# A change to a kernel

A Trainium2 kernel in Tile for eight cores. Each change is traced through the code before it is run; then its result is given, and at the end why.

## The reference

~~~python
import numpy as np
import jax
import jax.numpy as jnp
def _softmax(x, axis=-1):
    return jax.nn.softmax(x, axis=axis)
def _gelu(x):
    return jax.nn.gelu(x, approximate=True)
def _silu(x):
    return jax.nn.silu(x)
def _sigmoid(x):
    return jax.nn.sigmoid(x)
def _layernorm(x, axis=-1, eps=1e-05):
    m = jnp.mean(x, axis=axis, keepdims=True)
    v = jnp.var(x, axis=axis, keepdims=True)
    return (x - m) / jnp.sqrt(v + eps)
def _scatter_add(tgt, idx, src, axis=0):
    return tgt.at[idx].add(src)
def _segment_sum(src, seg, n):
    return jax.ops.segment_sum(src, seg, n)
kernel_name = 'mk_flamingo_gated_d1_seqx_r4_a04bdc'
def setup_float32(seed: int=0):
    np.random.seed(seed)
    _w = jnp.asarray
    def _rec_inputs():
        import jax
        import jax.numpy as jnp
        _rk = jax.random.key(0)
        x = -0.0002928 + 1 * jax.random.normal(jax.random.fold_in(_rk, 1), (16, 512, 256), jnp.float32)
        _lenS = 512 - jax.random.randint(jax.random.fold_in(_rk, 7), (16,), 0, max(1, 512 // 4) + 1, jnp.int32)
        _lenS2 = 1601 - jax.random.randint(jax.random.fold_in(_rk, 8), (16,), 0, max(1, 1601 // 4) + 1, jnp.int32)
        _ctx_1024P = jax.random.normal(jax.random.fold_in(_rk, 11), (16, 16, 256), jnp.float32)
        _ctx_1024c = jax.random.dirichlet(jax.random.fold_in(_rk, 511), 0.3 * jnp.ones((16,), jnp.float32), (16, 1601))
        _ctx_1024t = jnp.einsum('bsk,bkd->bsd', _ctx_1024c, _ctx_1024P)
        _ctx_1024t = _ctx_1024t * jax.lax.rsqrt(jnp.mean(jnp.square(_ctx_1024t)) + 1e-12) * 0.953939
        ctx_1024 = -0.000292821 + 1.00034 * (_ctx_1024t + 0.3 * jax.random.normal(jax.random.fold_in(_rk, 611), (16, 1601, 256), jnp.float32))
        _g = jax.random.normal(jax.random.fold_in(_rk, 9001), (2, 1), jnp.float32)
        _g = jnp.sign(_g) * jnp.maximum(jnp.abs(_g), 1.0) + (_g == 0) * 1.0
        g_xattn = _g[0]
        g_ffn = _g[1]
        return (x, ctx_1024, g_xattn, g_ffn)
    x, ctx_1024, g_xattn, g_ffn = _rec_inputs()
    def _L0_xattn_setup():
        import jax, jax.numpy as jnp
        import numpy as np
        HIDDEN = 256
        HEADS = 16
        HEAD_DIM = HIDDEN // HEADS
        SCALE = 1.0 / np.sqrt(HEAD_DIM).astype(np.float32)
        key = jax.random.key(0)
        ks = jax.random.split(key, 8)
        b, t = (2, 512)
        x = jax.random.normal(ks[0], (b, t, HIDDEN), dtype=jnp.float32)
        context = x
        s = 0.02
        Wq = jax.random.normal(ks[1], (HIDDEN, HIDDEN), dtype=jnp.float32) * s
        Wk = jax.random.normal(ks[2], (HIDDEN, HIDDEN), dtype=jnp.float32) * s
        Wv = jax.random.normal(ks[3], (HIDDEN, HIDDEN), dtype=jnp.float32) * s
        Wo = jax.random.normal(ks[4], (HIDDEN, HIDDEN), dtype=jnp.float32) * s
        bo = jnp.zeros((HIDDEN,), dtype=jnp.float32)
        return {'x': x, 'context': context, 'Wq': Wq, 'Wk': Wk, 'Wv': Wv, 'Wo': Wo, 'bo': bo}
    _L0_xattn_all = _L0_xattn_setup()
    _L0_xattn_in = {k: v for k, v in _L0_xattn_all.items() if k in ('Wq', 'Wk', 'Wv', 'Wo', 'bo')}
    del _L0_xattn_all
    def _L0_ffn_setup():
        import jax, jax.numpy as jnp
        import numpy as np
        CAPACITY = 2
        B, S, D, E, I = (4, 1024, 256, 8, 1024)
        key = jax.random.key(0)
        k0, k1, k2, k3, k4 = jax.random.split(key, 5)
        x = jax.random.normal(k0, (B, S, D), dtype=jnp.float32)
        gate_w = jax.random.normal(k1, (E, D), dtype=jnp.float32) * 0.006
        w_gate = jax.random.normal(k2, (E, I, D), dtype=jnp.float32) * (1.0 / np.sqrt(D))
        w_up = jax.random.normal(k3, (E, I, D), dtype=jnp.float32) * (1.0 / np.sqrt(D))
        w_down = jax.random.normal(k4, (E, D, I), dtype=jnp.float32) * (1.0 / np.sqrt(I))
        return {'x': x, 'gate_w': gate_w, 'w_gate': w_gate, 'w_up': w_up, 'w_down': w_down}
    _L0_ffn_all = _L0_ffn_setup()
    _L0_ffn_in = {k: v for k, v in _L0_ffn_all.items() if k in ('gate_w', 'w_gate', 'w_up', 'w_down')}
    del _L0_ffn_all
    return {'x': x, 'ctx_1024': ctx_1024, 'g_xattn': g_xattn, 'g_ffn': g_ffn, 'L0_xattn_Wq': _L0_xattn_in['Wq'], 'L0_xattn_Wk': _L0_xattn_in['Wk'], 'L0_xattn_Wv': _L0_xattn_in['Wv'], 'L0_xattn_Wo': _L0_xattn_in['Wo'], 'L0_xattn_bo': _L0_xattn_in['bo'], 'L0_ffn_gate_w': _L0_ffn_in['gate_w'], 'L0_ffn_w_gate': _L0_ffn_in['w_gate'], 'L0_ffn_w_up': _L0_ffn_in['w_up'], 'L0_ffn_w_down': _L0_ffn_in['w_down']}
def reference_float32(x, ctx_1024, g_xattn, g_ffn, L0_xattn_Wq, L0_xattn_Wk, L0_xattn_Wv, L0_xattn_Wo, L0_xattn_bo, L0_ffn_gate_w, L0_ffn_w_gate, L0_ffn_w_up, L0_ffn_w_down):
    import jax
    import jax.numpy as jnp
    def _L0_xattn_ref(x, context, Wq, Wk, Wv, Wo, bo):
        import jax, jax.numpy as jnp
        import numpy as np
        HIDDEN = 256
        HEADS = 16
        HEAD_DIM = HIDDEN // HEADS
        SCALE = 1.0 / np.sqrt(HEAD_DIM).astype(np.float32)
        b, t, c = x.shape
        kv_t = context.shape[1]
        q = x @ Wq.T
        k = context @ Wk.T
        v = context @ Wv.T
        q = q.reshape(b, t, HEADS, HEAD_DIM).transpose(0, 2, 1, 3)
        k = k.reshape(b, kv_t, HEADS, HEAD_DIM).transpose(0, 2, 1, 3)
        v = v.reshape(b, kv_t, HEADS, HEAD_DIM).transpose(0, 2, 1, 3)
        scores = jnp.einsum('bhqd,bhkd->bhqk', q, k) * SCALE
        causal = jnp.tril(jnp.ones((t, kv_t), dtype=bool))
        scores = jnp.where(causal[None, None, :, :], scores, -jnp.inf)
        probs = jax.nn.softmax(scores, axis=-1)
        y = jnp.einsum('bhqk,bhkd->bhqd', probs, v)
        y = y.transpose(0, 2, 1, 3).reshape(b, t, c)
        return y @ Wo.T + bo
    def _L0_ffn_ref(x, gate_w, w_gate, w_up, w_down):
        import jax, jax.numpy as jnp
        import numpy as np
        CAPACITY = 2
        B, S, D = x.shape
        E = gate_w.shape[0]
        k = S // E * CAPACITY
        logits = jnp.einsum('bsd,ed->bse', x, gate_w)
        affinity = jax.nn.softmax(logits, axis=-1)
        affinity = jnp.transpose(affinity, (0, 2, 1))
        gating, idx = jax.lax.top_k(affinity, k)
        bidx = jnp.arange(B)[:, None, None]
        x_in = x[bidx, idx]
        h = jax.nn.silu(jnp.einsum('bekd,eid->beki', x_in, w_gate)) * jnp.einsum('bekd,eid->beki', x_in, w_up)
        x_e = jnp.einsum('beki,edi->bekd', h, w_down)
        out = jnp.zeros_like(x).at[bidx, idx].add(gating[..., None] * x_e)
        return out
    x = x + jnp.tanh(g_xattn[0]) * _L0_xattn_ref(_layernorm(x, axis=-1), ctx_1024, L0_xattn_Wq, L0_xattn_Wk, L0_xattn_Wv, L0_xattn_Wo, L0_xattn_bo)
    x = x + jnp.tanh(g_ffn[0]) * _L0_ffn_ref(_layernorm(x, axis=-1), L0_ffn_gate_w, L0_ffn_w_gate, L0_ffn_w_up, L0_ffn_w_down)
    return x
_drawn_inputs = setup_float32
def setup_float32(seed=0):
    import zlib
    import numpy as np
    out = dict(_drawn_inputs(seed))
    spreads = {'L0_xattn_bo': (0.0, 0.1)}
    factors = {'L0_xattn_Wq': 8.0, 'L0_xattn_Wk': 8.0}
    for name, (base, spread) in spreads.items():
        noise = np.random.default_rng([zlib.crc32(name.encode()), seed]).standard_normal(out[name].shape)
        drawn = base * np.exp(spread * noise) if base else spread * noise
        out[name] = jnp.asarray(drawn.astype(out[name].dtype))
    for name, factor in factors.items():
        out[name] = (out[name] * factor).astype(out[name].dtype)
    return out
def setup_inputs():
    return {k: jnp.asarray(v).astype(jnp.bfloat16) for k, v in setup_float32(0).items()}
def reference(**inputs):
    out = reference_float32(**{k: v.astype(jnp.float32) for k, v in inputs.items()})
    return jax.tree.map(lambda v: v.astype(jnp.bfloat16), out)
~~~

## The kernel

This version passes the check below.

~~~python
from contextlib import ExitStack, nullcontext
from concourse import bass, mybir
BF = mybir.dt.bfloat16
F32 = mybir.dt.float32
I32 = mybir.dt.int32
OP = mybir.AluOpType
AF = mybir.ActivationFunctionType
AX = mybir.AxisListType
MESH = ("core_a", "core_b", "hbm")
NB = 2
NSUB = 32
SHIFT = 60.0
NEG = -1e30
def input_shard_spec():
    e = (MESH, None, None)
    return {
        "x": e,
        "ctx_1024": e,
        "L0_ffn_w_gate": e,
        "L0_ffn_w_up": e,
        "L0_ffn_w_down": e,
    }
class K:
    pass
def setup(tc, ins, k):
    nc = tc.nc
    V, A, G, PE = nc.vector, nc.scalar, nc.gpsimd, nc.tensor
    c = k.const
    pi = c.tile([128, 1], I32, name="pi")
    G.iota(pi[:], pattern=[[0, 1]], base=0, channel_multiplier=1)
    k.ones = c.tile([128, 128], BF, name="ones")
    G.memset(k.ones[:], 1.0)
    k.ident = c.tile([128, 128], BF, name="ident")
    G.affine_select(k.ident[:], k.ones[:], pattern=[[-1, 128]], compare_op=OP.is_equal, fill=0.0, base=0, channel_multiplier=1)
    warm = c.tile([128, 1], F32, name="warm")
    A.activation(warm[:], k.ones[:, 0:1], AF.Exp)
    k.x = [k.m2.tile([128, 4, 256], BF, name=f"x{b}", tag="x", bufs=2) for b in range(NB)]
    k.ctx = [k.m2.tile([128, 4, 256], BF, name=f"ctx{b}", tag="ctx", bufs=2) for b in range(NB)]
    k.nat = {w: k.m2.tile([128, 2, 256], BF, name=f"nat{w}", tag="nat", bufs=4) for w in ("Wq", "Wk", "Wv", "Wo")}
    gg = k.gg = c.tile([128, 2], BF, name="gg")
    natgw = k.natgw = c.tile([8, 256], BF, name="natgw")
    bo = k.bo = c.tile([1, 256], BF, name="bo")
    natg = k.natg = k.w4.tile([128, 8, 256], BF, name="natg", tag="S", bufs=4)
    natu = k.natu = k.w4.tile([128, 8, 256], BF, name="natu", tag="S", bufs=4)
    natd = k.natd = k.w4.tile([128, 2, 1024], BF, name="natd", tag="S", bufs=4)
    def rows(a):
        return a.rearrange("(t p) d -> p t d", p=128)
    nc.sync.dma_start(out=k.x[0][:, 0:2], in_=rows(ins["x"][0])[:, 0:2])
    nc.scalar.dma_start(out=k.nat["Wq"][:], in_=rows(ins["L0_xattn_Wq"][:]))
    nc.sync.dma_start(out=k.x[0][:, 2:4], in_=rows(ins["x"][0])[:, 2:4])
    nc.scalar.dma_start(out=k.nat["Wk"][:], in_=rows(ins["L0_xattn_Wk"][:]))
    nc.sync.dma_start(out=k.ctx[0][:], in_=rows(ins["ctx_1024"][0, 0:512, :]))
    nc.scalar.dma_start(out=k.nat["Wv"][:], in_=rows(ins["L0_xattn_Wv"][:]))
    nc.sync.dma_start(out=gg[:, 0:1], in_=ins["g_xattn"][:].partition_broadcast(128))
    nc.sync.dma_start(out=gg[:, 1:2], in_=ins["g_ffn"][:].partition_broadcast(128))
    nc.sync.dma_start(out=k.x[1][:], in_=rows(ins["x"][1]))
    nc.sync.dma_start(out=k.ctx[1][:], in_=rows(ins["ctx_1024"][1, 0:512, :]))
    nc.sync.dma_start(out=natg[:], in_=rows(ins["L0_ffn_w_gate"][0]))
    nc.sync.dma_start(out=natu[:], in_=rows(ins["L0_ffn_w_up"][0]))
    nc.sync.dma_start(out=natd[:], in_=ins["L0_ffn_w_down"][0].rearrange("(t p) i -> p t i", p=128))
    nc.sync.dma_start(out=k.nat["Wo"][:], in_=rows(ins["L0_xattn_Wo"][:]))
    nc.sync.dma_start(out=bo[:], in_=ins["L0_xattn_bo"][:].unsqueeze(0))
    nc.sync.dma_start(out=natgw[:], in_=ins["L0_ffn_gate_w"][:])
    k.wT = {}
    for w in ("Wq", "Wk"):
        k.wT[w] = k.sb.tile([128, 2, 512], BF, name=f"T{w}")
        G.memset(k.wT[w][:].rearrange("p a (h z) -> p a h z", z=32)[:, :, :, 16:32], 0.0)
    k.mhalf = c.tile([128, 4], F32, name="mhalf")
    G.memset(k.mhalf[:], -0.5)
    pg = c.tile([128, 4], I32, name="pg")
    V.tensor_scalar(pg[:, 0:1], pi[:], 31, None, op0=OP.bitwise_and)
    V.tensor_scalar(pg[:, 1:2], pi[:], 15, None, op0=OP.bitwise_and)
    V.tensor_scalar(pg[:, 2:3], pi[:], 4, None, op0=OP.logical_shift_right)
    V.tensor_scalar(pg[:, 3:4], pi[:], 5, None, op0=OP.logical_shift_right)
    pf = k.pf = c.tile([128, 4], F32, name="pf")
    V.tensor_copy(pf[:], pg[:])
    ksel2 = c.tile([128, 2], F32, name="ksel2")
    V.tensor_scalar(ksel2[:], pf[:, 0:1].broadcast_to([128, 2]), 17.0, None, op0=OP.is_equal)
    k.qbias = c.tile([128, 1], F32, name="qbias")
    V.tensor_scalar(k.qbias[:], ksel2[:, 0:1], -SHIFT, None, op0=OP.mult)
    k.ksel = c.tile([128, 1], F32, name="ksel")
    V.scalar_tensor_tensor(k.ksel[:], pf[:, 0:1], 16.0, ksel2[:, 0:1], op0=OP.is_equal, op1=OP.add)
    lows = c.tile([128, 1], F32, name="lows")
    V.tensor_scalar(lows[:], pf[:, 0:1], 16.0, None, op0=OP.is_lt)
    k.jblk = c.tile([128, 4], BF, name="jblk")
    for j in range(4):
        V.tensor_scalar(k.jblk[:, j : j + 1], pf[:, 3:4], float(j), lows[:, 0:1], op0=OP.is_equal, op1=OP.mult)
    k.nident = c.tile([128, 128], BF, name="nident")
    G.tensor_scalar(k.nident[:], k.ident[:], -1.0, None, op0=OP.mult)
    k.smask = c.tile([128, NSUB], BF, name="smask")
    G.memset(k.smask[:], 0.0)
    G.affine_select(k.smask[:], k.smask[:], pattern=[[-1, NSUB]], compare_op=OP.is_ge, fill=NEG, base=0, channel_multiplier=1)
    k.mp = [c.tile([128, 4, 4, 32], BF, name=f"mp{i}") for i in range(2)]
    for i in range(2):
        G.memset(k.mp[i][:], 0.0)
    k.vaug = [k.sb.tile([128, 4, 16, 17], BF, name=f"vaug{b}") for b in range(NB)]
    for b in range(NB):
        G.memset(k.vaug[b][:, :, :, 16:17], 1.0)
    k.ri = k.sb.tile([128, NB, 4, 4, 4], F32, name="ri")
def setup_late(tc, k):
    nc = tc.nc
    V, G = nc.vector, nc.gpsimd
    c = k.const
    k.tri = c.tile([128, 128], BF, name="tri")
    G.affine_select(k.tri[:], k.ones[:], pattern=[[1, 128]], compare_op=OP.is_gt, fill=0.0, base=0, channel_multiplier=-1)
    k.identf = c.tile([128, 128], F32, name="identf")
    G.tensor_copy(k.identf[:], k.ident[:])
    k.iotar = c.tile([128, 128], BF, name="iotar")
    G.iota(k.iotar[:], pattern=[[1, 128]], base=0, channel_multiplier=0, allow_small_or_imprecise_dtypes=True)
    pi = c.tile([128, 1], I32, name="pi2")
    G.iota(pi[:], pattern=[[0, 1]], base=0, channel_multiplier=1)
    k.iotap = c.tile([128, 1], F32, name="iotap")
    G.tensor_copy(k.iotap[:], pi[:])
    er = c.tile([128, 8], F32, name="er")
    G.iota(er[:], pattern=[[1, 8]], base=0, channel_multiplier=0, allow_small_or_imprecise_dtypes=True)
    sel = c.tile([128, 8], F32, name="sel")
    V.tensor_scalar(sel[:], er[:], k.pf[:, 2:3], None, op0=OP.is_equal)
    jn = c.tile([128, 1], F32, name="jn")
    V.tensor_scalar(jn[:], k.pf[:, 1:2], 0.0, None, op0=OP.is_gt)
    k.selj = c.tile([128, 8], BF, name="selj")
    V.tensor_scalar(k.selj[:], sel[:], jn[:, 0:1], None, op0=OP.mult)
    k.bd = c.tile([128, 8, 16], BF, name="bd")
    V.tensor_copy(k.bd[:], k.selj[:].unsqueeze(2).broadcast_to([128, 8, 16]))
    k.jw = c.tile([128, 6], F32, name="jw")
    for r in range(6):
        V.tensor_scalar(k.jw[:, r : r + 1], k.pf[:, 1:2], float(1 << (20 - 4 * r)), None, op0=OP.mult)
def weights(tc, k, which):
    nc = tc.nc
    for w in which:
        ps = k.mm.tile([128, 2, 256], BF, name="wps", tag="st")
        for ti in range(2):
            for to in range(2):
                nc.tensor.transpose(ps[:, ti, to * 128 : to * 128 + 128], k.nat[w][:, to, ti * 128 : ti * 128 + 128], k.ident[:])
        if w in ("Wq", "Wk"):
            tv = k.wT[w][:].rearrange("p a (h z) -> p a h z", z=32)
            nc.scalar.copy(tv[:, :, :, 0:16], ps[:].rearrange("p a (h d) -> p a h d", d=16))
        else:
            t = k.wT[w] = k.sb.tile([128, 2, 256], BF, name=f"T{w}")
            if w == "Wo":
                nc.vector.tensor_scalar(t[:], ps[:], k.tg[:, 0:1], None, op0=OP.mult)
            else:
                nc.vector.tensor_copy(t[:], ps[:])
def expert_weights(tc, k):
    nc = tc.nc
    k.evg = k.big.tile([128, 8, 2, 1024], BF, name="evg")
    k.evu = k.big.tile([128, 8, 2, 1024], BF, name="evu")
    k.evd = k.big.tile([128, 8, 8, 256], BF, name="evd")
    mine = []
    for n, nat in enumerate((k.natg, k.natu, k.natd)):
        m = k.w4.tile([128, 2048], BF, name=f"mine{n}", tag="S", bufs=4)
        for half in range(2):
            ps = k.mm.tile([128, 1024], BF, name="eps", tag=("yp", "rt")[half], bufs=1)
            for j in range(8):
                if n < 2:
                    src = nat[:, j, half * 128 : half * 128 + 128]
                else:
                    ic, dc = half * 4 + j // 2, j % 2
                    src = nat[:, dc, ic * 128 : ic * 128 + 128]
                nc.tensor.transpose(ps[:, j * 128 : j * 128 + 128], src, k.ident[:])
            (nc.vector.tensor_copy, nc.scalar.copy)[half](m[:, half * 1024 : half * 1024 + 1024], ps[:])
        mine.append(m)
    groups = [list(range(8))]
    dsts = (k.evg, k.evu, k.evd)
    flat = [d[:].rearrange("p e a b -> p e (a b)") for d in dsts]
    with tc.collective(replica_groups=groups, shared_outs=flat, sems=3) as cc:
        incs = []
        for n in range(3):
            incs.append(cc.remote_dma_broadcast_einops(flat[n], mine[n][:], remote_sem=cc.sems[n], repeat="R p f -> S p R f"))
        for n in range(3):
            cc.wait_inc(cc.sems[n], incs[n], acquire=[flat[n]])
def layernorm(tc, k, src, dst, E):
    nc = tc.nc
    V, G = nc.vector, nc.gpsimd
    st = k.small.tile([128, 4, 6], F32, name="st")
    mv = k.small.tile([128, 4, 2], F32, name="mv")
    for t in range(4):
        V.bn_stats(st[:, t, :], src[:, t, :])
        V.bn_aggr(mv[:, t, :], st[:, t, :])
    ve = k.small.tile([128, 4], F32, name="ve")
    V.tensor_scalar(ve[:], mv[:, :, 1], 1e-5, None, op0=OP.add)
    rs = k.small.tile([128, 4], F32, name="rs")
    G.tensor_tensor(rs[:], ve[:], k.mhalf[:], op=OP.pow)
    for t in range(4):
        E.tensor_scalar(dst[:, t, :], src[:, t, :], mv[:, t, 0:1], rs[:, t : t + 1], op0=OP.subtract, op1=OP.mult)
def transpose_tokens(tc, k, src, dst, copy, tag="st"):
    nc = tc.nc
    if tag == "sc":
        ps = k.sc.tile([128, 2, 512], BF, name="tps", tag="sc")
    else:
        ps = k.mm.tile([128, 2, 512], BF, name="tps", tag=tag, bufs={"st": 2, "rt": 1}[tag])
    for t in range(4):
        for dc in range(2):
            nc.tensor.transpose(ps[:, dc, t * 128 : t * 128 + 128], src[:, t, dc * 128 : dc * 128 + 128], k.ident[:])
    for dc in range(2):
        copy(dst[:, dc], ps[:, dc])
def project(tc, k, b, s):
    nc = tc.nc
    V, A, PE = nc.vector, nc.scalar, nc.tensor
    first = b == 0
    s.xT = k.m2.tile([128, 2, 512], BF, name="xT", tag="pj", bufs=4)
    s.cT = k.m2.tile([128, 2, 512], BF, name="cT", tag="pj", bufs=4)
    copy = A.copy if first else V.tensor_copy
    transpose_tokens(tc, k, s.xh, s.xT, copy, "sc" if first else "st")
    transpose_tokens(tc, k, k.ctx[b], s.cT, copy, "sc" if first else "st")
    s.q = k.w4.tile([128, 4, 512], BF, name="q", tag="w4")
    s.kT = k.w4.tile([128, 4, 512], BF, name="kT", tag="w4")
    s.kb = k.m2.tile([128, 4, 4, NSUB], BF, name="kb", tag="nat", bufs=4)
def project_k(tc, k, s, g, after, first=False):
    nc = tc.nc
    V, G, PE = nc.vector, nc.gpsimd, nc.tensor
    ps = k.sc.tile([128, 512], F32, name="kps", tag="sc") if first else k.mm.tile([128, 512], F32, name="kps", tag="st")
    with issue_after(tc, after):
        for dc in range(2):
            PE.matmul(ps[:], k.wT["Wk"][:, dc, g * 128 : g * 128 + 128], s.cT[:, dc, :], start=dc == 0, stop=dc == 1)
    V.tensor_scalar(s.kT[:, g, :], ps[:], k.ksel[:, 0:1], None, op0=OP.add)
    (V if first else G).tensor_tensor(
        s.kb[:, g],
        s.kT[:, g, 0:NSUB].unsqueeze(1).broadcast_to([128, 4, NSUB]),
        k.jblk[:].unsqueeze(2).broadcast_to([128, 4, NSUB]),
        op=OP.mult,
    )
def project_q(tc, k, s, g, after, first=False):
    nc = tc.nc
    PE = nc.tensor
    ps = k.sc.tile([128, 512], F32, name="qps", tag="sc") if first else k.mm.tile([128, 512], F32, name="qps", tag="st")
    with issue_after(tc, after):
        for dc in range(2):
            PE.matmul(ps[:], k.wT["Wq"][:, dc, g * 128 : g * 128 + 128], s.xT[:, dc, :], start=dc == 0, stop=dc == 1)
    if first:
        return nc.scalar.activation(s.q[:, g, :], ps[:], AF.Identity, bias=k.qbias[:, 0:1], scale=0.25)
    else:
        nc.vector.tensor_scalar(s.q[:, g, :], ps[:], 0.25, k.qbias[:, 0:1], op0=OP.mult, op1=OP.add)
def project_v(tc, k, b, s, after):
    nc = tc.nc
    V, PE = nc.vector, nc.tensor
    s.v = k.vaug[b]
    cT = s.cT
    for kp in range(2):
        ps = k.mm.tile([128, 2, 256], F32, name="vps", tag="st")
        with issue_after(tc, after):
            for k2 in range(2):
                kt = kp * 2 + k2
                for dc in range(2):
                    PE.matmul(ps[:, k2, :], cT[:, dc, kt * 128 : kt * 128 + 128], k.wT["Wv"][:, dc, :], start=dc == 0, stop=dc == 1)
        V.tensor_copy(s.v[:, kp * 2 : kp * 2 + 2, :, 0:16], ps[:].rearrange("p a (h d) -> p a h d", d=16))
def issue_after(tc, ins):
    return tc.issue_after(ins.ins) if ins is not None else nullcontext()
def stand_in(tc, k, s, g, after):
    nc = tc.nc
    V, PE = nc.vector, nc.tensor
    ps = k.mm.tile([128, 4, 4, NSUB], F32, name="mps", tag="st")
    last = None
    with issue_after(tc, after):
        for qt in range(4):
            with issue_after(tc, last):
                PE.matmul(ps[:, qt], s.q[:, g, qt * 128 : qt * 128 + 128], s.kb[:, g], start=True, stop=qt > 0)
            if qt == 0:
                last = PE.matmul(ps[:, 0], k.ident[:], k.smask[:].unsqueeze(1).broadcast_to([128, 4, NSUB]), start=False, stop=True)
    V.tensor_reduce(k.mp[g % 2][:, :, :, 16], ps[:], axis=AX.X, op=OP.max)
    return last
def lower(tc, k, s, g, after):
    nc = tc.nc
    V, PE = nc.vector, nc.tensor
    mp = k.mp[g % 2]
    mt = k.mm.tile([128, 512], F32, name="mt", tag="st")
    with issue_after(tc, after):
        for qt in range(4):
            PE.matmul(mt[:, qt * 128 : qt * 128 + 128], mp[:, qt].rearrange("p j z -> p (j z)"), k.nident[:], start=True, stop=True)
    return V.tensor_tensor(s.q[:, g, :], s.q[:, g, :], mt[:], op=OP.add)
KTS = ((0,), (1,), (2, 3))
LAG = 3
def scores(tc, k, b, s, g, jp, kts, mask=None):
    nc = tc.nc
    ps = k.sc.tile([128, 2, 512], F32, name="scps", tag="sc")
    n = sum(512 - 128 * kt for kt in kts)
    pt = k.pt.tile([128, 2, n], BF, name=f"pt{kts[0]}")
    last = None
    o = 0
    for kt in kts:
        w = 512 - 128 * kt
        for u in range(2):
            r = 32 * (2 * jp + u)
            with issue_after(tc, last if mask is not None else None):
                last = nc.tensor.matmul(
                    ps[:, u, o : o + w],
                    s.kT[r : r + 32, g, kt * 128 : kt * 128 + 128],
                    s.q[r : r + 32, g, kt * 128 : 512],
                    start=True,
                    stop=mask is None,
                )
            if mask is not None:
                with issue_after(tc, last):
                    last = nc.tensor.matmul(ps[:, u, o : o + 128], k.ident[:], mask, start=False, stop=True)
        o += w
    ex = nc.scalar.activation(pt[:], ps[:, :, 0:n], AF.Exp)
    o = 0
    for kt in kts:
        d = pt[:, :, o : o + 128]
        nc.gpsimd.affine_select(d, d, pattern=[[0, 2], [1, 128]], compare_op=OP.is_ge, fill=0.0, base=0, channel_multiplier=-1)
        o += 512 - 128 * kt
    return pt, last, ex
def values(tc, k, b, s, g, jp, kts, pt):
    nc = tc.nc
    V, PE = nc.vector, nc.tensor
    if jp == 0 and kts[0] == 0:
        s.ypt = k.mm.tile([128, 512], F32, name="yps", tag="yp", bufs=1)
    yp = s.ypt[:, 0:272].rearrange("p (a b c) -> p a b c", a=4, b=4)
    o = 0
    for kt in kts:
        for u in range(2):
            j = 2 * jp + u
            for qt in range(kt, 4):
                p = o + (qt - kt) * 128
                begin = kt == 0 and j == 0 and qt == 0
                with issue_after(tc, None if begin else s.begin):
                    mm = PE.matmul(yp[:, qt, j, :], pt[:, u, p : p + 128], s.v[:, kt, 4 * g + j, :], start=begin, stop=kt == qt, skip_group_check=True)
                if begin:
                    s.begin = mm
        o += 512 - 128 * kt
    if jp == 1 and kts[0] == 2:
        y4 = s.y[:].rearrange("p t (g j d) -> p t g j d", g=4, j=4)
        ri = k.ri[:, b, g]
        V.reciprocal(ri, yp[:, :, :, 16])
        V.tensor_tensor(y4[:, :, g], yp[:, :, :, 0:16], ri.unsqueeze(3).broadcast_to([128, 4, 4, 16]), op=OP.mult)
def attention(tc, k, s, batches, startup, hooks, behind):
    chunks = [(b, g, jp, kts) for b in batches for g in range(4) for jp in range(2) for kts in KTS]
    groups = [(b, g) for b in batches for g in range(4)]
    for b in batches:
        s[b].y = k.m2.tile([128, 4, 256], BF, name="y", tag="y", bufs=2)
    pts = []
    s0 = s[batches[0]]
    ex = project_q(tc, k, s0, 0, None, True)
    project_k(tc, k, s0, 0, None, True)
    last = stand_in(tc, k, s0, 0, None)
    low = lower(tc, k, s0, 0, None)
    startup(last, low, ex)
    start, work = behind
    ex = None
    for c in range(len(chunks) + LAG):
        if c in hooks:
            with issue_after(tc, last), issue_after(tc, low), issue_after(tc, ex):
                hooks[c]()
        if c < len(chunks):
            b, g, jp, kts = chunks[c]
            pt, last, ex = scores(tc, k, b, s[b], g, jp, kts)
            pts.append(pt)
        if c == 0:
            project_v(tc, k, batches[0], s0, last)
            project_k(tc, k, s0, 1, last)
            project_q(tc, k, s0, 1, last)
        for d in (LAG + 1, LAG):
            if c >= d and ((c - d) % 6 == 0) == (d > LAG):
                b, g, jp, kts = chunks[c - d]
                with issue_after(tc, last if c < len(chunks) else None):
                    values(tc, k, b, s[b], g, jp, kts, pts[c - d])
        G = c // 6
        if G + 1 < len(groups):
            b, g = groups[G + 1]
            if c % 6 == 1:
                stand_in(tc, k, s[b], g, last)
            if c % 6 == 3:
                low = lower(tc, k, s[b], g, last)
        if G + 2 < len(groups):
            b, g = groups[G + 2]
            if c % 6 == 2:
                project_k(tc, k, s[b], g, last)
            if c % 6 == 4:
                project_q(tc, k, s[b], g, last)
                if g == 0:
                    project_v(tc, k, b, s[b], last)
        if c >= start:
            with issue_after(tc, last):
                next(work, None)
                next(work, None)
    for _ in work:
        pass
def denominators_bad(tc, k):
    nc = tc.nc
    V = nc.vector
    ri = k.ri[:].rearrange("p b g t j -> p (b g t j)")
    lo = k.small.tile([128, 128], BF, name="rlo", bufs=1)
    V.tensor_scalar(lo[:], ri, 1e-30, None, op0=OP.is_ge)
    ok = k.small.tile([128, 128], BF, name="rok", bufs=1)
    V.scalar_tensor_tensor(ok[:], ri, 1e30, lo[:], op0=OP.is_le, op1=OP.mult)
    ps = k.mm.tile([1, 128], F32, name="okps", tag="rt", bufs=1)
    nc.tensor.matmul(ps[:], k.ones[:, 0:1], ok[:], start=True, stop=True)
    n = k.small.tile([1, 1], F32, name="okn", bufs=1)
    V.tensor_reduce(n[:], ps[:], axis=AX.X, op=OP.add)
    bad = k.small.tile([1, 1], I32, name="bad", bufs=1)
    V.tensor_scalar(bad[:], n[:], 16384.0, None, op0=OP.is_le)
    return nc.values_load(bad[0:1, 0:1], min_val=0, max_val=1, skip_runtime_bounds_check_because="a comparison's result is 0 or 1")
def exact_attention(tc, k, ins, b, s):
    nc = tc.nc
    V, G, PE = nc.vector, nc.gpsimd, nc.tensor
    k.x[b] = k.m2.tile([128, 4, 256], BF, name="xa", tag="x", bufs=2)
    nc.sync.dma_start(out=k.x[b][:], in_=ins["x"][b].rearrange("(t p) d -> p t d", p=128))
    k.ctx[b] = k.m2.tile([128, 4, 256], BF, name="ctxa", tag="ctx", bufs=2)
    nc.sync.dma_start(out=k.ctx[b][:], in_=ins["ctx_1024"][b, 0:512, :].rearrange("(t p) d -> p t d", p=128))
    s.xh = k.m2.tile([128, 4, 256], BF, name="xha", tag="pj", bufs=4)
    layernorm(tc, k, k.x[b], s.xh, V)
    project(tc, k, 1, s)
    for g in range(4):
        project_k(tc, k, s, g, None)
        project_q(tc, k, s, g, None)
    project_v(tc, k, b, s, None)
    s.y = k.m2.tile([128, 4, 256], BF, name="ya", tag="pj", bufs=4)
    for g in range(4):
        for qt in range(4):
            n = 128 * qt + 128
            for jp in range(2):
                ps = k.sc.tile([128, 2, 512], F32, name="aps", tag="sc")
                for u in range(2):
                    r = 32 * (2 * jp + u)
                    PE.matmul(ps[:, u, 0:n], s.q[r : r + 32, g, n - 128 : n], s.kT[r : r + 32, g, 0:n], start=True, stop=False)
                    PE.matmul(ps[:, u, n - 128 : n], k.ident[:], k.above, start=False, stop=True)
                V.tensor_reduce(k.mp[g % 2][:, qt, 2 * jp : 2 * jp + 2, 16], ps[:, :, 0:n], axis=AX.X, op=OP.max)
        lower(tc, k, s, g, None)
        for jp in range(2):
            for kts in KTS:
                pt, _, _ = scores(tc, k, b, s, g, jp, kts)
                values(tc, k, b, s, g, jp, kts, pt)
def residual(tc, k, b, s):
    nc = tc.nc
    V, PE = nc.vector, nc.tensor
    yT = k.m2.tile([128, 2, 512], BF, name="yT", tag="ctx", bufs=2)
    transpose_tokens(tc, k, s.y, yT, (V.tensor_copy, nc.scalar.copy)[b], "rt")
    yield
    for h in range(2):
        ps = k.mm.tile([128, 2, 256], F32, name="ops", tag="rt", bufs=1)
        for u in range(2):
            t = 2 * h + u
            PE.matmul(ps[:, u], k.ones[0:1, :], k.bog[:], start=True, stop=False)
            for dc in range(2):
                PE.matmul(ps[:, u], yT[:, dc, t * 128 : t * 128 + 128], k.wT["Wo"][:, dc, :], start=False, stop=dc == 1)
        V.tensor_tensor(k.x1[b][:, 2 * h : 2 * h + 2, :], k.x[b][:, 2 * h : 2 * h + 2, :], ps[:], op=OP.add)
        yield
def route(tc, k, b, s):
    nc = tc.nc
    V, A, G, PE = nc.vector, nc.scalar, nc.gpsimd, nc.tensor
    sm = k.small
    layernorm(tc, k, k.x1[b], s.x2, V)
    yield
    xT = k.m2.tile([128, 2, 512], BF, name="x2T", tag="ctx", bufs=2)
    transpose_tokens(tc, k, s.x2, xT, (V.tensor_copy, A.copy)[b], "rt")
    yield
    lg = k.mm.tile([128, 4, 8], F32, name="lg", tag="rt", bufs=1)
    for t in range(4):
        for dc in range(2):
            PE.matmul(lg[:, t, :], xT[:, dc, t * 128 : t * 128 + 128], k.gwT[:, dc, :], start=dc == 0, stop=dc == 1)
    mx = sm.tile([128, 4], F32, name="mx")
    V.tensor_reduce(mx[:], lg[:], axis=AX.X, op=OP.max)
    ex = sm.tile([128, 4, 8], F32, name="ex")
    V.tensor_tensor(ex[:], lg[:], mx[:].unsqueeze(2).broadcast_to([128, 4, 8]), op=OP.subtract)
    A.activation(ex[:], ex[:], AF.Exp)
    su = sm.tile([128, 4], F32, name="su")
    V.tensor_reduce(su[:], ex[:], axis=AX.X, op=OP.add)
    rr = sm.tile([128, 4], F32, name="rr")
    V.reciprocal(rr[:], su[:])
    aff = sm.tile([128, 4, 8], F32, name="aff")
    V.tensor_tensor(aff[:], ex[:], rr[:].unsqueeze(2).broadcast_to([128, 4, 8]), op=OP.mult)
    V.tensor_scalar(s.affb[:], aff[:], k.tg[:, 1:2], None, op0=OP.mult)
    yield
    ki = sm.tile([128, 4, 8], I32, name="ki")
    V.tensor_scalar(ki[:], aff[:].bitcast(I32), 6, None, op0=OP.logical_shift_right)
    key = sm.tile([128, 4, 8], F32, name="key")
    V.tensor_copy(key[:], ki[:])
    yield
    kps = k.mm.tile([128, 512], F32, name="kps", tag="rt", bufs=1)
    krep = k.m2.tile([128, 4, 8, 16], F32, name="krep", tag="x", bufs=2)
    V.tensor_copy(krep[:], key[:].unsqueeze(3).broadcast_to([128, 4, 8, 16]))
    for t in range(4):
        PE.transpose(kps[:, t * 128 : t * 128 + 128], krep[:, t].rearrange("p e j -> p (e j)"), k.identf[:])
    keyT = sm.tile([128, 512], F32, name="keyT", bufs=1)
    (V.tensor_copy, A.copy)[b](keyT[:], kps[:])
    yield
    cand = k.jw[:, 0:1]
    fa = sm.tile([128, 6], BF, name="fa")
    for r in range(6):
        junk = sm.tile([128, 512], BF, name="junk", bufs=1)
        cnt = sm.tile([128, 1], F32, name="cnt")
        V.tensor_scalar(junk[:], keyT[:], cand, None, op0=OP.is_ge, op1=OP.add, accum_out=cnt[:])
        V.tensor_scalar(fa[:, r : r + 1], cnt[:], 128.0, float(1 << (20 - 4 * r)), op0=OP.is_ge, op1=OP.mult)
        yield
        if r < 5:
            lop = k.mm.tile([128, 1], F32, name="lop", tag="rt", bufs=1)
            for r2 in range(r + 1):
                PE.matmul(lop[:], k.bd[:].rearrange("p e j -> p (e j)"), fa[:, r2 : r2 + 1], start=r2 == 0, stop=r2 == r)
            cd = sm.tile([128, 1], F32, name="cd")
            V.tensor_tensor(cd[:], lop[:], k.jw[:, r + 1 : r + 2], op=OP.add)
            cand = cd[:]
    fs = sm.tile([128, 6, 8], BF, name="fs")
    V.tensor_tensor(fs[:], k.selj[:].unsqueeze(1).broadcast_to([128, 6, 8]), fa[:].unsqueeze(2).broadcast_to([128, 6, 8]), op=OP.mult)
    yield
    lo = k.mm.tile([128, 8], F32, name="lo", tag="rt", bufs=1)
    for r in range(6):
        PE.matmul(lo[:], k.ones[:], fs[:, r, :], start=r == 0, stop=r == 5)
    lob = lo[:].unsqueeze(1).broadcast_to([128, 4, 8])
    m = sm.tile([128, 2, 4, 8], BF, name="m")
    V.tensor_tensor(m[:, 0], key[:], lob, op=OP.is_gt)
    V.tensor_tensor(m[:, 1], key[:], lob, op=OP.is_equal)
    yield
    pf = k.mm.tile([128, 3, 4, 8], F32, name="pf", tag="rt", bufs=1)
    PE.matmul(pf[:, 0:2], k.tri[:], m[:], start=True, stop=False, skip_group_check=True)
    for sh in range(1, 4):
        PE.matmul(pf[:, 0:2, sh:4, :], k.ones[:], m[:, :, 0 : 4 - sh, :], start=False, stop=sh == 3, skip_group_check=True)
    for t in range(4):
        PE.matmul(pf[:, 2, 0, :], k.ones[:], m[:, 0, t, :], start=t == 0, stop=t == 3, skip_group_check=True)
    cg = sm.tile([128, 8], F32, name="cg")
    V.tensor_scalar(cg[:], pf[:, 2, 0, :], -999.0, None, op0=OP.add)
    zq = sm.tile([128, 4, 8], F32, name="zq")
    V.tensor_tensor(zq[:], pf[:, 1], cg[:].unsqueeze(1).broadcast_to([128, 4, 8]), op=OP.add)
    V.tensor_tensor(zq[:], zq[:], m[:, 1], op=OP.mult)
    zg = sm.tile([128, 4, 8], F32, name="zg")
    V.scalar_tensor_tensor(zg[:], pf[:, 0], -999.0, m[:, 0], op0=OP.add, op1=OP.mult)
    pos = s.pos
    V.scalar_tensor_tensor(pos[:], zg[:], 999.0, zq[:], op0=OP.add, op1=OP.add)
    yield
    yield
    s.posb = sm.tile([128, 32], BF, name="posb")
    V.tensor_copy(s.posb[:], pos[:].rearrange("p t e -> p (t e)"))
    pp = k.mm.tile([32, 128], BF, name="pp", tag="rt", bufs=1)
    PE.transpose(pp[:], s.posb[:], k.ident[:])
    pT = sm.tile([32, 128], BF, name="pT")
    V.tensor_copy(pT[:], pp[:])
    nc.sync.dma_start(out=s.pd[:], in_=pT[:])
def gather_matrix(tc, k, s):
    nc = tc.nc
    if s.S is None:
        s.S = [k.w4.tile([128, 4, 4, 128], BF, name="S", tag="S", bufs=4) for _ in range(2)]
    for eh, E in ((0, nc.vector), (1, nc.gpsimd)):
        S = s.S[eh]
        for e4 in range(4):
            for t in range(4):
                E.tensor_scalar(S[:, t, e4, :], k.iotar[:], s.pos[:, t, eh * 4 + e4 : eh * 4 + e4 + 1], None, op0=OP.is_equal)
def scatter_matrix(tc, k, b, s):
    nc = tc.nc
    s.GT = []
    for th in range(2):
        pb = k.w4.tile([128, 2048], BF, name="pb", tag="w4")
        nc.sync.dma_start(out=pb[:], in_=s.pd[th * 16 : th * 16 + 16, :].rearrange("a b -> (a b)").partition_broadcast(128))
        gt = k.w4.tile([128, 2, 8, 128], BF, name="GT", tag="w4")
        nc.vector.tensor_scalar(gt[:].rearrange("p a b c -> p (a b c)"), pb[:], k.iotap[:, 0:1], None, op0=OP.is_equal)
        s.GT.append(gt)
def ffn(tc, k, b, s):
    nc = tc.nc
    V, A, G, PE = nc.vector, nc.scalar, nc.gpsimd, nc.tensor
    gate = k.small.tile([128, 8], F32, name="gate")
    xe = k.w4.tile([128, 8, 256], BF, name="xe", tag="w4")
    hs = []
    pds = {}
    def down(n, after):
        e, hf = n // 2, n % 2
        if hf == 0:
            pds[e] = k.mm.tile([128, 256], F32, name="pd", tag="st")
        with issue_after(tc, after):
            for i4 in range(4):
                PE.matmul(pds[e][:], hs[n][:, i4, :], k.evd[:, e, hf * 4 + i4, :], start=hf + i4 == 0, stop=hf * 4 + i4 == 7)
        if hf:
            A.mul(xe[:, e, :], pds[e][:], gate[:, e : e + 1])
    for eh in range(2):
        by_tanh = b == 0 and eh == 0
        xin = k.m2.tile([128, 2, 4, 128], BF, name="xin", tag="pj", bufs=4)
        for dc in range(2):
            ps = k.sc.tile([128, 512], F32, name="gps", tag="sc")
            for t in range(4):
                PE.matmul(ps[:], s.x2[:, t, dc * 128 : dc * 128 + 128], s.S[eh][:, t].rearrange("p e j -> p (e j)"), start=t == 0, stop=t == 3)
            A.copy(xin[:, dc].rearrange("p e j -> p (e j)"), ps[:])
        gp = k.mm.tile([128, 4], F32, name="gp", tag="st")
        for e4 in range(4):
            e = eh * 4 + e4
            for t in range(4):
                PE.matmul(gp[:, e4 : e4 + 1], s.S[eh][:, t, e4, :], s.affb[:, t, e : e + 1], start=t == 0, stop=t == 3)
        V.tensor_scalar(gate[:, eh * 4 : eh * 4 + 4], gp[:], 0.5 if by_tanh else 1.0, None, op0=OP.mult)
        for e4 in range(4):
            e = eh * 4 + e4
            for hf in range(2):
                h = k.m2.tile([128, 4, 128], BF, name="h", tag="nat", bufs=4)
                ps = k.sc.tile([128, 2, 512], F32, name="fps", tag="sc")
                for n, w in enumerate((k.evg, k.evu)):
                    for i4 in range(4):
                        ic = hf * 4 + i4
                        for dc in range(2):
                            last = PE.matmul(ps[:, n, i4 * 128 : i4 * 128 + 128], w[:, e, dc, ic * 128 : ic * 128 + 128], xin[:, dc, e4, :], start=dc == 0, stop=dc == 1)
                th = k.tt.tile([128, 512], BF, name="th")
                hv = h[:].rearrange("p a b -> p (a b)")
                if by_tanh:
                    A.activation(th[:], ps[:, 0, :], AF.Tanh, scale=0.5)
                    V.scalar_tensor_tensor(th[:], th[:], 1.0, ps[:, 0, :], op0=OP.add, op1=OP.mult)
                else:
                    A.activation(th[:], ps[:, 0, :], AF.Silu)
                V.tensor_tensor(hv, th[:], ps[:, 1, :], op=OP.mult)
                hs.append(h)
                if len(hs) > 2:
                    down(len(hs) - 3, last)
                yield
    down(14, None)
    down(15, None)
    scatter_matrix(tc, k, b, s)
    if s.ob is None:
        s.ob = k.m2.tile([128, 4, 256], BF, name="ob", tag="y", bufs=2)
    for t in range(4):
        ps = k.sc.tile([128, 256], F32, name="sps", tag="sc")
        for e in range(8):
            PE.matmul(ps[:], s.GT[t // 2][:, t % 2, e, :], xe[:, e, :], start=e == 0, stop=e == 7)
        V.tensor_tensor(s.ob[:, t, :], k.x1[b][:, t, :], ps[:], op=OP.add)
def collect(tc, k, b, s, outs):
    nc = tc.nc
    o = outs[0].rearrange("(r two) (t p) d -> two t p r d", two=2, p=128)
    ev = [k.w4.tile([128, 8, 256], BF, name="ev", tag="w4") for t in range(4)]
    with tc.collective(replica_groups=[list(range(8))], shared_outs=[e[:] for e in ev], sems=4) as cc:
        incs = [cc.remote_dma_broadcast_einops(ev[t][:], s.ob[:, t, :], remote_sem=cc.sems[t], repeat="R p f -> S p R f") for t in range(4)]
        for t in range(4):
            cc.wait_inc(cc.sems[t], incs[t], acquire=[ev[t][:]])
    for t in range(4):
        nc.sync.dma_start(out=o[b, t], in_=ev[t][:])
def kernel(tc, ins, outs):
    nc = tc.nc
    k = K()
    with ExitStack() as st:
        k.const = st.enter_context(tc.sbuf_pool(name="const", bufs=1))
        k.sb = st.enter_context(tc.sbuf_pool(name="sb", bufs=1))
        k.big = st.enter_context(tc.sbuf_pool(name="big", bufs=1))
        k.w4 = st.enter_context(tc.sbuf_pool(name="w4", bufs=6))
        k.m2 = st.enter_context(tc.sbuf_pool(name="m2", bufs=2))
        k.pt = st.enter_context(tc.sbuf_pool(name="pt", bufs=2))
        k.tt = st.enter_context(tc.sbuf_pool(name="tt", bufs=2))
        k.small = st.enter_context(tc.sbuf_pool(name="small", bufs=2))
        k.sc = st.enter_context(tc.psum_pool(name="sc", bufs=2))
        k.mm = st.enter_context(tc.psum_pool(name="mm", bufs=2))
        k.dram = st.enter_context(tc.tile_pool(name="dram", bufs=1, space=bass.MemoryType.DRAM))
        k.x1 = [k.sb.tile([128, 4, 256], F32, name=f"x1{b}") for b in range(NB)]
        setup(tc, ins, k)
        s = [K() for _ in range(NB)]
        for b in range(NB):
            s[b].x2 = k.sb.tile([128, 4, 256], BF, name=f"x2{b}")
            s[b].affb = k.sb.tile([128, 4, 8], BF, name=f"affb{b}")
            s[b].pos = k.sb.tile([128, 4, 8], F32, name=f"pos{b}")
            s[b].pd = k.dram.tile([32, 128], BF, name=f"pd{b}")
            s[b].S = s[b].ob = None
        for b in range(NB):
            s[b].xh = k.m2.tile([128, 4, 256], BF, name="xh", tag="y", bufs=2)
        weights(tc, k, ("Wq", "Wk"))
        layernorm(tc, k, k.x[0], s[0].xh, nc.vector)
        project(tc, k, 0, s[0])
        weights(tc, k, ("Wv",))
        k.tg = k.const.tile([128, 2], F32, name="tg")
        def startup(pe, dve, act):
            with issue_after(tc, pe), issue_after(tc, dve), issue_after(tc, act):
                layernorm(tc, k, k.x[1], s[1].xh, nc.vector)
                expert_weights(tc, k)
        def late():
            nc.scalar.activation(k.tg[:], k.gg[:], AF.Tanh)
            setup_late(tc, k)
            weights(tc, k, ("Wo",))
            gw = k.mm.tile([128, 2, 8], BF, name="gwps", tag="st")
            for dc in range(2):
                nc.tensor.transpose(gw[:, dc, :], k.natgw[:, dc * 128 : dc * 128 + 128], k.ident[0:8, 0:8])
            k.gwT = k.const.tile([128, 2, 8], BF, name="gwT")
            nc.vector.tensor_copy(k.gwT[:], gw[:])
            k.bog = k.bo
            nc.vector.tensor_scalar(k.bog[:], k.bo[:], k.tg[0:1, 0:1], None, op0=OP.mult)
        def finish(b):
            yield from residual(tc, k, b, s[b])
            yield from route(tc, k, b, s[b])
        attention(tc, k, s, (0, 1), startup, {6: lambda: project(tc, k, 1, s[1]), 18: late}, (27, finish(0)))
        gather_matrix(tc, k, s[0])
        late = finish(1)
        for _ in ffn(tc, k, 0, s[0]):
            for _ in range(2):
                next(late, None)
        for _ in late:
            pass
        gather_matrix(tc, k, s[1])
        bad = denominators_bad(tc, k)
        with tc.If(bad > 0, preferred_fallthrough_block=True):
            masks = k.m2.tile([128, 2, 128], BF, name="masks", tag="nat", bufs=4)
            k.above, k.below = masks[:, 0], masks[:, 1]
            nc.gpsimd.memset(k.above, 0.0)
            nc.gpsimd.affine_select(k.above, k.above, pattern=[[-1, 128]], compare_op=OP.is_ge, fill=NEG, base=0, channel_multiplier=1)
            nc.gpsimd.memset(k.below, 0.0)
            nc.gpsimd.affine_select(k.below, k.below, pattern=[[1, 128]], compare_op=OP.is_ge, fill=NEG, base=0, channel_multiplier=-1)
            for b in range(1):
                exact_attention(tc, k, ins, b, s[b])
                gather_matrix(tc, k, s[b])
            for _ in ffn(tc, k, 0, s[0]):
                pass
        collect(tc, k, 0, s[0], outs)
        for _ in ffn(tc, k, 1, s[1]):
            pass
        collect(tc, k, 1, s[1], outs)
~~~

## The check

Each version is built for the chip and then run in the instruction-level simulator with its race detector on. The run must end, and the outputs must be finite and agree with the reference within bounds. A version can fail by a data race, a semaphore race, a deadlock, NaN or inf, wrong values, a read of memory that it has not written, or a refusal by the build. The simulator fills memory that was never written with NaN and refuses most reads of bytes that still belong to an earlier tile. Tile gives a tile its slot at its first write; tiles of one tag take their slots in the order in which the code first writes them, while other ready work may be reordered; a deadlock over slots is found when the kernel is built.

## Change 1, to the kernel above

~~~diff
--- before.py
+++ after.py
@@ -193,10 +193,9 @@
             nc.tensor.transpose(ps[:, dc, t * 128 : t * 128 + 128], src[:, t, dc * 128 : dc * 128 + 128], k.ident[:])
     for dc in range(2):
         copy(dst[:, dc], ps[:, dc])
-def project(tc, k, b, s):
+def project(tc, k, b, s, first=False):
     nc = tc.nc
     V, A, PE = nc.vector, nc.scalar, nc.tensor
-    first = b == 0
     s.xT = k.m2.tile([128, 2, 512], BF, name="xT", tag="pj", bufs=4)
     s.cT = k.m2.tile([128, 2, 512], BF, name="cT", tag="pj", bufs=4)
     copy = A.copy if first else V.tensor_copy
@@ -398,7 +397,7 @@
     nc.sync.dma_start(out=k.ctx[b][:], in_=ins["ctx_1024"][b, 0:512, :].rearrange("(t p) d -> p t d", p=128))
     s.xh = k.m2.tile([128, 4, 256], BF, name="xha", tag="pj", bufs=4)
     layernorm(tc, k, k.x[b], s.xh, V)
-    project(tc, k, 1, s)
+    project(tc, k, b, s)
     for g in range(4):
         project_k(tc, k, s, g, None)
         project_q(tc, k, s, g, None)
@@ -417,7 +416,7 @@
         lower(tc, k, s, g, None)
         for jp in range(2):
             for kts in KTS:
-                pt, _, _ = scores(tc, k, b, s, g, jp, kts)
+                pt, _, _ = scores(tc, k, b, s, g, jp, kts, k.below)
                 values(tc, k, b, s, g, jp, kts, pt)
 def residual(tc, k, b, s):
     nc = tc.nc
@@ -641,7 +640,7 @@
             s[b].xh = k.m2.tile([128, 4, 256], BF, name="xh", tag="y", bufs=2)
         weights(tc, k, ("Wq", "Wk"))
         layernorm(tc, k, k.x[0], s[0].xh, nc.vector)
-        project(tc, k, 0, s[0])
+        project(tc, k, 0, s[0], True)
         weights(tc, k, ("Wv",))
         k.tg = k.const.tile([128, 2], F32, name="tg")
         def startup(pe, dve, act):
@@ -679,8 +678,10 @@
             nc.gpsimd.affine_select(k.above, k.above, pattern=[[-1, 128]], compare_op=OP.is_ge, fill=NEG, base=0, channel_multiplier=1)
             nc.gpsimd.memset(k.below, 0.0)
             nc.gpsimd.affine_select(k.below, k.below, pattern=[[1, 128]], compare_op=OP.is_ge, fill=NEG, base=0, channel_multiplier=-1)
-            for b in range(1):
+            for b in range(NB):
                 exact_attention(tc, k, ins, b, s[b])
+                for _ in finish(b):
+                    pass
                 gather_matrix(tc, k, s[b])
             for _ in ffn(tc, k, 0, s[0]):
                 pass
~~~

### Trace

1. The hunks in order.
 - `project` takes `first=False` in place of `first = b == 0`. It touches the `pj`, `w4` and `nat` tags, and PSUM tag `sc` or `st`.
 - `exact_attention` calls `project(tc, k, b, s)` instead of passing 1.
 - `scores` in the exact path receives `k.below`, giving extra matmuls into the `sc` banks.
 - The first call becomes `project(tc, k, 0, s[0], True)`.
 - The branch loops over `range(NB)` and runs `finish(b)`, that is `residual` and `route`. It touches tags `ctx`, `x`, `rt`, `small`, the tiles `x1`, `x2`, `affb`, `pos`, and DRAM `pd`.

2. Do the callers of `project` keep their paths?
 - The first call passes True, so it still uses `A.copy` and tag `sc`, as `b == 0` gave.
 - The hook `6: lambda: project(tc, k, 1, s[1])` takes the default False, as `b == 1` gave.
 - In the branch, b=0 gives False: tag `st`, VectorE copies, and `k.ctx[0]`, which `exact_attention` has just loaded. The old line read `k.ctx[1]` for batch 0.
 - No name is left undefined.

3. Mask operands. `masks[:, 0]` and `masks[:, 1]` are written by GpSimd memset and `affine_select` in SBUF, before the loop.
 - `k.below` has pattern `[[1, 128]]` and multiplier -1, so it keeps column ≥ partition. Scores hold keys on partitions and queries on columns, so future keys get -1e30.
 - `k.ident` as stationary and `mask` as moving are both bf16 `[128, 128]`. The output is 128 fp32 columns. Legal for TensorE.

4. Does the mask accumulation break the written-bits? Take kts=(2,3), u=0.
 - kt=2 writes columns 0:256 with `start=True`; the mask adds to 0:128 with `start=False`. Then kt=3 writes 256:384 with `start=True`, and its mask adds to 256:384.
 - The Trainium skill's PSUM page says a first matmul clears the bits of the whole 2 KiB bank but leaves the data. A second start could therefore turn a pending mask of kt=2 into an overwrite.
 - With a mask, each matmul is issued under `issue_after(tc, last)`, and `last` is updated by every one, so both of kt=2's come before kt=3's start. TensorE matmuls start and complete in program order.
 - u=0 and u=1 are different 2 KiB banks of the `[128, 2, 512]` tile. For kts=(0,) the span is 512 columns, exactly one bank.

5. Is the partial `stop` refused? The score matmul leaves the group open over 0:256 and the mask's stop covers 0:128 only; a second group then starts in that bank. The branch's own `aps` lines end a wide group with a narrow stop the same way, and that form was accepted. They hold no second group, so they settle this only in part. A stop mark has no effect on the hardware's data, and each new group names disjoint columns. What a check would say about the second group is not printed; no printed line shows a conflict.

6. Row tiles. The score matmul uses rows r:r+32 and the mask all 128 rows, into one bank. Can they collide? The skill warns of writes from different row tiles of one tiling mode. Here a full-array matmul follows a 32-row one that it shares rows with, under an issue edge. No printed line shows the pair running together.

7. Slots in the branch, tag by tag.
 - `nat`, 4 slots: `masks` lives until the last `scores` of b=1; `kb` for b=0 and b=1 take two more. The `h` tiles of the later `ffn(0)` come after those, when `masks` and both `kb` have had their last reads. The earlier `h` tiles end with the first `ffn(0)`.
 - `pj`, 4 slots: xha, xT, cT, ya for b=0. For b=1, xha replaces the first xha, already transposed; xT and cT replace ones whose projections are done; ya replaces a tile whose last read is the transpose in `residual(0)`, run by `finish(0)` earlier in program order.
 - `ctx`, 2 slots: ctxa, yT, x2T, then ctxa, yT, x2T. Each third tile waits for one whose reader is earlier: x2T of b=0 waits for ctxa's transpose; ctxa of b=1 waits for yT's `Wo` matmuls.
 - `x`, 2 slots: xa, krep, xa, krep. xa of b=0 is last read by the residual add, before the next xa is written. krep is 4·8·16·4 = 2048 bytes, equal to x's 4·256·2, so no growth.
 - `w4`, 6 slots: q and kT for two batches make four; afterwards `ffn(0)` takes xe, pb, GT, pb, GT, with the attention reads behind it.
 - `S` and `ob` are not allocated again: `s.S` is set for both batches by the two `gather_matrix` calls, and `s[0].ob` by the first `ffn(0)`.
 - No cycle is found.

8. PSUM: `sc` takes 2·2 banks, `st` 2, `yp` 1, `rt` 1: 8 in all. `finish` uses `rt` alone, one tile after another. In the branch `finish(b)` runs to its end before the next `exact_attention`.

9. Are `finish`'s inputs written? It is a closure over `k` and `s`. The rebinding `late = finish(1)` does not touch the name `finish`. `k.wT["Wo"]`, `k.bog`, `k.gwT`, `k.tg`, `k.tri`, `k.selj`, `k.bd`, `k.identf` come from the hook at chunk 18 and sit in single-buffer pools under their own names, so they stay. `s.y` is ya, filled for all four g at `jp == 1 and kts[0] == 2`. `k.x[b]` is the reloaded xa.

10. Rewrites of shared tiles. `x1`, `x2`, `affb`, `S` are written again inside the branch after readers in the first `ffn(0)`, and `pos` after its readers in `gather_matrix`; Tile tracks these accesses. `pd[0]` is rewritten by a sync-queue DMA after the earlier `scatter_matrix` read it, then read again; it is a Tile DRAM tile, so those accesses get waits. For b=1, `ffn(1)` runs after the branch and reads the new values or, branch skipped, the old. Both are complete.

11. Is the branch taken on the drawn inputs? `bad` fires if a reciprocal leaves [1e-30, 1e30]. Scores have spread near 6.5 and the shift is 60, so a sum near exp(-60) ≈ 1e-26 gives about 1e26, inside the window. A row would have to exceed its stand-in by well over 100 to fire. The ordinary path is arithmetically unchanged.

12. Weighing. The riskiest new access is the mask accumulation in a bank that receives a second start; `with issue_after(tc, last if mask is not None else None)` closes it. The rest is slot order in the branch, which holds tag by tag. The residue is an unseen rule on groups or on the longer branch. The forecast is a pass.

Verdict before the run: it passes the check (chance of passing: 86 in 100).

### Result

The version passed the check.

## Why change 1 passed

A near version gave wrong values:

~~~text
AssertionError: relative error 7.455691e-01 > 2e-2
assert 0.7455691489903032 < 0.02
~~~

From that version to this one:

~~~diff
--- before.py
+++ after.py
@@ -194,8 +194,7 @@
     for dc in range(2):
         copy(dst[:, dc], ps[:, dc])
-def project(tc, k, b, s):
+def project(tc, k, b, s, first=False):
     nc = tc.nc
     V, A, PE = nc.vector, nc.scalar, nc.tensor
-    first = b == 0
     s.xT = k.m2.tile([128, 2, 512], BF, name="xT", tag="pj", bufs=4)
     s.cT = k.m2.tile([128, 2, 512], BF, name="cT", tag="pj", bufs=4)
@@ -399,5 +398,5 @@
     s.xh = k.m2.tile([128, 4, 256], BF, name="xha", tag="pj", bufs=4)
     layernorm(tc, k, k.x[b], s.xh, V)
-    project(tc, k, 1, s)
+    project(tc, k, b, s)
     for g in range(4):
         project_k(tc, k, s, g, None)
@@ -418,5 +417,5 @@
         for jp in range(2):
             for kts in KTS:
-                pt, _, _ = scores(tc, k, b, s, g, jp, kts)
+                pt, _, _ = scores(tc, k, b, s, g, jp, kts, k.below)
                 values(tc, k, b, s, g, jp, kts, pt)
 def residual(tc, k, b, s):
@@ -642,5 +641,5 @@
         weights(tc, k, ("Wq", "Wk"))
         layernorm(tc, k, k.x[0], s[0].xh, nc.vector)
-        project(tc, k, 0, s[0])
+        project(tc, k, 0, s[0], True)
         weights(tc, k, ("Wv",))
         k.tg = k.const.tile([128, 2], F32, name="tg")
@@ -680,7 +679,11 @@
             nc.gpsimd.memset(k.below, 0.0)
             nc.gpsimd.affine_select(k.below, k.below, pattern=[[1, 128]], compare_op=OP.is_ge, fill=NEG, base=0, channel_multiplier=-1)
-            for b in range(1):
+            for b in range(NB):
                 exact_attention(tc, k, ins, b, s[b])
-                nc.vector.tensor_copy(s[0].ob[:], s[0].y[:])
+                for _ in finish(b):
+                    pass
+                gather_matrix(tc, k, s[b])
+            for _ in ffn(tc, k, 0, s[0]):
+                pass
         collect(tc, k, 0, s[0], outs)
         for _ in ffn(tc, k, 1, s[1]):
~~~

The branch always runs. In `denominators_bad`, `ok` holds 128 × 128 zeros or ones, so `n` is at most 16384, and `V.tensor_scalar(bad[:], n[:], 16384.0, None, op0=OP.is_le)` gives 1 even when every denominator is good. That rule comes from the code.

The outputs therefore come from what the branch leaves. It could most easily break by carrying recomputed attention to `ob` without the steps that follow attention. `for _ in finish(b)` rebuilds `x1`, `x2`, `affb` and `pos` from the new `s.y`. Then `gather_matrix` rebuilds `S`, and `ffn(tc, k, 0, s[0])` rewrites `s[0].ob` before `collect`. `ffn` for batch 1 follows the branch.

The near version has `nc.vector.tensor_copy(s[0].ob[:], s[0].y[:])` there instead. It sends batch 0's bare attention, with no `Wo`, residual or FFN. Its `project(tc, k, 1, s)` also reads `k.ctx[1]` for batch 0. Half the output is wrong, which likely explains 7.455691e-01.

`project(tc, k, b, s)` now takes the right context. `k.below` puts -1e30 on future keys before `Exp`; its absence alone was not run.

The starting kernel took the branch too. Without `finish`, its `ffn` recomputed the same batch 0 result from the ordinary `x2` and `pos`.

On a chip. No chip run of this version is shown, and a pass in the simulator leaves that open.

The trace in hindsight. Step 11 is false. "`bad` fires if a reciprocal leaves [1e-30, 1e30]" should read that it fires every time, since `n` cannot exceed 16384 and the test is `is_le` 16384. Its remark that the ordinary path is arithmetically unchanged is thus beside the point. Its score spread near 6.5 does follow from the setup (weights of 0.02 × 8 over 256 inputs give q and k a spread near 2.56, and 2.56² is about 6.55), but it does not decide the guard. Step 10's "branch skipped, the old" cannot happen. Step 7 speaks of the last reads of both `kb`, but the branch never calls `stand_in`, so there `kb` is only written; the slot order holds all the same.

What decided the pass is steps 2, 3, 4, 7 and 9, which check the branch itself. The outcome was reached with the branch taken for a rare fallback. The pass settles step 5's doubt: the second group beside a narrow stop was accepted. Step 6's row-tile question is settled for the simulator only.

To carry over. When a change edits a guarded fallback, work out the guard at its extreme value, here a count of 16384 against `is_le` 16384.0, before calling the arm rare; then follow what the arm writes to the buffer that is sent.
